# A change to a kernel

A Trainium2 kernel in raw Bass. Each change is traced through the code before it is run; then its result is given, and at the end why.

## The inputs

The reference program's inputs, by name, type and shape:

~~~text
x: float32 [4, 256, 256]
itok_BxS_13_99985: int32 [4, 256]
ctx_2048: float32 [4, 256, 256]
L0_attn_W_in: float32 [1344, 256]
L0_attn_conv_w: float32 [768, 4]
L0_attn_dt_bias: float32 [64]
L0_attn_A_log: float32 [64]
L0_attn_D: float32 [64]
L0_attn_norm_w: float32 [512]
L0_attn_W_out: float32 [256, 512]
L0_ffn_conv_w: float32 [256, 2]
L0_ffn_Wq: float32 [256, 128]
L0_ffn_Wk: float32 [256, 128]
L0_ffn_Wv: float32 [256, 256]
L0_ffn_Wg: float32 [256, 256]
L0_ffn_router_w: float32 [16, 16, 2]
L0_ffn_Wout: float32 [256, 256]
~~~

## The kernel

This version passes the check below. Parts that the changes do not touch are left out, as marked.

~~~python
from contextlib import ExitStack
import concourse.bass as bass
from concourse import mybir
ALU = mybir.AluOpType
ACT = mybir.ActivationFunctionType
F32 = mybir.dt.float32
I32 = mybir.dt.int32
BF16 = mybir.dt.bfloat16
AX_X = mybir.AxisListType.X
P = 128
B, L, D = 4, 256, 256
C = L // P
KD = D // P
HID, H, PH, N = 512, 64, 8, 128
# ... lines 15 to 20 left out
QH, QK, QV = 16, 8, 16
DK, DV = 128, 256
PAIR_AT = [sum(B - d for d in range(lag)) for lag in range(B)]
# ... lines 24 to 33 left out
USES = [NL, NL + 1]
NU = sum(USES)
SUMMED = [n - NL + 1 for n in USES]
NTERM = NU + C
def shape_constants():
# ... lines 39 to 42 left out
    for s, (lv, i) in enumerate(SRC):
# ... lines 44 to 47 left out
    for lv, (par, blk) in enumerate(LEVELS):
# ... lines 49 to 54 left out
    inv_freq = (1.0 / np.float32(10000.0) ** (np.arange(0, QK, 2, dtype=np.float32) / np.float32(QK))).astype(np.float32)
    ang = np.arange(B, dtype=np.float32)[:, None] * inv_freq[None, :]
    cos, sin = np.cos(ang), np.sin(ang)
    rot = np.zeros((P, C, B, 2, QK), np.float32)
    rot[:, :, :, 0] = np.concatenate([cos, cos], 1)
    rot[:, :, :, 1] = np.concatenate([-sin, sin], 1)
    sign = np.ones((P, 1), np.float32)
    sign[P // 2:] = -1.0
    return {"decay_masks": decay.reshape(P, -1), "cb_masks": cb.reshape(P, -1), "ident": ident,
            "rot": rot.reshape(P, -1), "sign": sign}
def decoder_layer(nc, t, out):
    ctx = ExitStack()
    with ctx:
        def sb(name, shape, dt=F32):
            return ctx.enter_context(nc.sbuf_tensor(name, shape, dt))
        def sem(name):
            return ctx.enter_context(nc.semaphore(name))
        PS = ctx.enter_context(nc.psum_tensor("PS", [P, 8, 512], F32))
        x_all = sb("x_all", [P, C * B, D])
        w_out = sb("w_out", [P, MZ, D])
        conv_w = sb("conv_w", [P, MX, 4])
        norm_w = sb("norm_w", [P, MZ])
        d_bc = sb("d_bc", [P, H])
        dt_bias = sb("dt_bias", [P, 1])
        a_log = sb("a_log", [P, 1])
        sign = sb("sign", [P, 1])
        ident = sb("ident_sb", [P, P])
        decay_m = sb("decay_m", [P, NSLOT + 1, P])
        cb_m = sb("cb_m", [P, NL, P])
        ctxw = sb("ctxw", [P, E, KD, D])
# ... lines 85 to 90 stand in the diff
        st = sb("st", [P, B * C, 6])
        mv = sb("mv", [P, B * C, 2])
        ve = sb("ve", [P, B * C])
        rs = sb("rs", [P, B * C])
        mhalf = sb("mhalf", [P, B * C])
        eps_col = sb("eps_col", [P, 1])
        ones = sb("ones", [P, 1])
        avec = sb("avec", [P, 1])
        zT_all = sb("zT_all", [P, MZ, B * L])
        xs_all = sb("xs_all", [P, B * C, HID])
        cb_all = sb("cb_all", [P, B, C + 1, P])
        dtok_all = sb("dtok_all", [P, B * C, P])
        ARENA = 28100
        arena = sb("arena", [P, ARENA])
        def places(region, at, *shapes):
            views = []
            for shape in shapes:
                size = 1
                for n in shape:
                    size *= n
                assert at + size <= region.shape[1]
                v = region[:, at:at + size]
                names = "abcde"[:len(shape)]
                if len(shape) > 1:
                    v = v.rearrange(f"p ({' '.join(names)}) -> p {' '.join(names)}",
                                    **dict(zip(names[1:], shape[1:])))
                views.append(v)
                at += size
            return views
        hT_all, acc, xc, dt_raw, sp1, sp2 = places(
            arena, 0, (KD, B * L), (MX, L), (MX, L), (B * L,), (B * L,), (B * L,))
        ex_all, src = places(arena, 0, (B, NSLOT, C, H), (C, NS, HID))
        CHUNKS = B * NSLOT * C * H + C * NS * HID
        cbm, junk, xsd, srcx, coefd, yzT, sq, cbd, ms, rms, term = places(
            arena, CHUNKS, (C, NL + 1, P), (C, P), (C, HID), (HID,), (C, H), (C, MZ, P), (C, MZ, P),
            (C,), (C,), (C,), (NTERM, HID))
        h_sb, ids_f, ge_f, w_in = places(arena, CHUNKS, (2, C, D), (B * L,), (3, B * L // 2), (KD, WIN))
# ... lines 128 to 142 stand in the diff
        def before(b, per, k):
            return per * b + k
        sems = {}
        def counted(name, per):
            sems[name] = (sem(name), per)
            return sems[name][0]
        in_x = [sem(f"in_x{c}") for c in range(C)]
        in_ident, in_dt, in_w1, in_small, in_const, in_ids, in_late = (sem(n) for n in
            ("in_ident", "in_dt", "in_w1", "in_small", "in_const", "in_ids", "in_late"))
# ... lines 152 to 205 left out
        x2_ready = counted("x2_ready", 1)
        set3 = sem("set3")
        ln3 = counted("ln3", 5)
        rs3_ready = counted("rs3_ready", 1)
        pm_far_ready = counted("pm_far_ready", 1)
        h3_ready = counted("h3_ready", 1)
        h3T_ps = counted("h3T_ps", 1)
        h3T_sb = counted("h3T_sb", 1)
        conv3 = counted("conv3", 2)
# ... lines 215 to 223 stand in the diff
        oc_ready, osq_ready, ocg_ready, hvar_ready, dev_ready, og_ready = (sem(n) for n in
            ("oc_ready", "osq_ready", "ocg_ready", "hvar_ready", "dev_ready", "og_ready"))
        ogT_ps, ogT_sb, o3_ps, out_ready = (sem(n) for n in ("ogT_ps", "ogT_sb", "o3_ps", "out_ready"))
# ... lines 227 to 232 stand in the diff
            body(0, first=True, last=False)
            with eng.Fori(1, B - 1) as b:
                body(b, first=False, last=False)
            body(B - 1, first=False, last=True)
        def tok(ap, b):
            return ap[..., bass.ts(b, L)]
        def heads(ap):
            return ap.rearrange("p (h d) -> p h d", d=PH)
        def over_head(ap):
            return ap.unsqueeze(2).broadcast_to([P, H, PH])
# ... lines 243 to 249 left out
        def terms(c):
            at = sum(USES[:c]) + c
            return [*range(at, at + USES[c] + 1)]
        block = ctx.enter_context(nc.Block())
        @block.sync
        def _(sp):
# ... lines 256 to 269 left out
            sp.dma_start(decay_m[:, :, :], t["decay_masks"].rearrange("p (s j) -> p s j", j=P)).then_inc(in_const, 16)
            sp.dma_start(cb_m[:, :, :], t["cb_masks"].rearrange("p (s j) -> p s j", j=P)).then_inc(in_const, 16)
# ... lines 272 to 275 left out
            sp.dma_start(w3[:, :, :], t["w3"].rearrange("(k p) n -> p k n", p=P)).then_inc(in_late, 16)
            sp.dma_start(conv3_w[:, :, :], t["conv3_w"].rearrange("(k p) w -> p k w", p=P)).then_inc(in_late, 16)
            sp.dma_start(rw[:, :, :, :], t["router_w"].partition_broadcast(P)).then_inc(in_late, 16)
            sp.dma_start(w_out3[:, :, :], t["w_out3"].rearrange("(k p) n -> p k n", p=P)).then_inc(in_late, 16)
            sp.dma_start(rot[:, :, :, :], t["rot"].rearrange("p (i s d) -> p i s d", i=C * B, s=2)).then_inc(in_late, 16)
            for c in range(C):
                for i in range(2):
                    sp.wait_ge(out_ready, 2 * c + i + 1)
                    slots = slice(c * B + 2 * i, c * B + 2 * i + 2)
# ... lines 285 to 288 left out
        def _(pe):
            for name in ("hT_ps", "xbc_ps", "z_ps", "tok_ps", "ex_ps", "p_ps", "yT_ps", "o1_ps",
                         "h2T_ps", "s_ps", "y2_ps", "h3T_ps", "pr_ps"):
                pe.sem_inc(*sems[name])
            pe.wait_ge(in_ident, 16)
            with pe.Fori(0, B // 2) as pair:
                for i in range(2):
                    pe.wait_ge(hT_sb, before(pair, 2, i + 1))
# ... lines 297 to 310 left out
            def xbc_product(b):
                for q in range(MX // 2):
                    pe.wait_ge(taps, before(b, 18, 6 * q + 6))
# ... lines 314 to 319 left out
            def z_product(b):
                pe.wait_ge(z_sb, before(b, 1, 1))
# ... lines 322 to 326 left out
            def by_token(b):
                pe.wait_ge(tok_sb, before(b, 3, 3))
# ... lines 329 to 353 left out
            def exponents(b):
                pe.wait_ge(ex_sb, before(b, 2, 2))
# ... lines 356 to 365 left out
            def product(b, c, u, lv):
                if u < 2:
                    pe.wait_ge(p_taken, before(b, NU, NU - 1 + u))
# ... lines 369 to 386 left out
            def sum_terms(b, c):
                pe.wait_ge(p_taken, after(b, NU, sum(USES[:c + 1])))
                pe.wait_ge(summed, after(b, sum(SUMMED), sum(SUMMED[:c + 1])))
                pe.wait_ge(yz_ready, after(b, C, c) if c else before(b, C, C))
# ... lines 391 to 399 left out
            def project(b, c):
                pe.wait_ge(yz_ready, after(b, C, c + 1))
                pe.wait_ge(x1_ready, after(b, C, c) if c else before(b, C, C))
# ... lines 403 to 409 left out
            def expert_transpose(j):
                pe.wait_ge(hm_ready, before(j, 1, 1))
# ... lines 412 to 417 left out
            def chunks(b, first, last):
                for c in range(C):
# ... lines 420 to 422 left out
                    for j, lv in enumerate(levels_of(c)):
                        product(b, c, sum(USES[:c]) + j, lv)
                        if not (first and c == 0) and j == 1:
                            sum_terms(*gate)
                        if c == 0 and j == 1 and not last:
                            exponents(b + 1)
                        if not (first and c == 0):
# ... lines 430 to 433 left out
                        if last and c and j == 1:
                            pe.wait_ge(ex_sb, after(B - 1, 2, 2))
                            expert_transpose(0)
            pe.wait_ge(in_const, 32)
# ... lines 438 to 446 left out
            def up(b, m):
                pe.wait_ge(hm_ready, after(b, 1, 1))
                pe.wait_ge(p_ready, before(b, 1, 1))
# ... lines 450 to 455 left out
            def down(b):
                pe.wait_ge(pm_ready, after(b, 1, 1))
                pe.wait_ge(pm_far_ready, after(b, 1, 1))
                pe.wait_ge(x2_ready, before(b, 1, 1))
# ... lines 460 to 465 left out
            def retention_transpose(b):
                pe.wait_ge(h3T_sb, before(b, 1, 1))
                pe.wait_ge(h3_ready, after(b, 1, 1))
                for c in range(2):
                    for k in range(KD):
                        mm = pe.transpose(PS[:, 3, (c * KD + k) * P:(c * KD + k + 1) * P],
                                          h3[:, c, k * P:(k + 1) * P], ident[:, :])
                mm.then_inc(h3T_ps, 1)
# ... lines 474 to 482 stand in the diff
                for c in range(2):
                    for k in range(KD):
                        mm = pe.matmul(PS[:, 6, c * DV:(c + 1) * DV], xc3[:, c, k, :],
                                       w3[:, k, 2 * DK + DV:], start=(k == 0), stop=(k == KD - 1))
                mm.then_inc(pr_ps, 1)
            def experts(b, first, last):
                up(b, 0)
                if first:
# ... lines 491 to 494 left out
                if not first:
                    queries_values(b - 1)
                    if not last:
                        output_gates(b - 1)
                if not last:
                    expert_transpose(b + 1)
                if first:
# ... lines 502 to 504 left out
                if last:
                    output_gates(b - 1)
            passes(pe, experts)
            retention_transpose(B - 1)
# ... lines 509 to 514 stand in the diff
                    if c:
                        pe.wait_ge(ogT_sb, i + 1)
                    for b in range(2):
                        for k in range(KD):
                            col = (b * KD + k) * P
                            mm = pe.transpose(PS[:, i, col:col + P],
                                              og[:, c, 2 * i * DV + col:2 * i * DV + col + P], ident[:, :])
                    mm.then_inc(ogT_ps, 1)
                if c:
                    pe.wait_ge(pr_sb, after(B - 1, 3, 3))
# ... lines 525 to 532 left out
        def _(act):
            for name in ("hT_sb", "tap3", "z_sb", "xc_ready", "tok_sb", "ex_sb", "sq_ready", "diag_sum", "seam_ready",
                         "sg_ready", "h3T_sb", "xc3_ready", "pr_sb"):
# ... lines 536 to 538 left out
            with act.Fori(0, B // 2) as pair:
                for i in range(2):
                    act.wait_ge(hT_ps, after(pair, 2, i + 1))
                    act.wait_ge(in_ident, 16)
                    act.activation(hT_all[:, :, bass.ds((2 * pair + i) * L, L)],
# ... lines 544 to 556 left out
            def copy_by_token(b):
                for c in range(C):
                    act.wait_ge(tok_ps, after(b, 3, c + 1))
                    act.wait_ge(in_w1, 32)
                    act.activation(xs_all[:, b * C + c, :], PS[:, 7 - c, :], ACT.Copy).then_inc(tok_sb, 1)
# ... lines 562 to 565 left out
            def in_projection(b, first, last):
                for q in range(MX // 2):
                    act.wait_ge(xbc_ps, after(b, 3, q + 1))
                    act.wait_ge(xc_ready, before(b, 3, q + 1))
                    for m in range(2):
                        ins = act.activation(acc[:, 2 * q + m, :], PS[:, 2 + q, m * L:(m + 1) * L], ACT.Identity,
                                             scale=conv_w[:, 2 * q + m, 3:4])
                    ins.then_inc(tap3, 1)
# ... lines 574 to 579 left out
                act.wait_ge(tok_ps, before(b, 3, 3))
# ... lines 581 to 599 left out
            def squares(b, c):
                act.wait_ge(o1_ps, before(b, C, c + 1))
                act.wait_ge(yz_ready, after(b, C, c + 1))
                act.activation(sq[:, c, :, :], yzT[:, c, :, :], ACT.Square).then_inc(sq_ready, 1)
            def seam_copy(b):
                act.wait_ge(p_taken, before(b, NU, USES[0] + 1))
                act.wait_ge(in_w1, 32)
                act.activation(cbm[:, 1, NL, :], cb_all[:, b, C, :], ACT.Copy).then_inc(seam_ready, 1)
            def diagonal(b, c):
                act.wait_ge(coef_ready, before(b, C, c + 1))
                act.wait_ge(diag_ready, after(b, C, c + 1))
                act.activation(junk[:, c, :], junk[:, c, :], ACT.Copy, accum_out=cbd[:, c:c + 1]).then_inc(diag_sum, 1)
            def chunks(b, first, last):
                seam_copy(b)
                if not first:
                    squares(b - 1, 1)
                if not last:
# ... lines 617 to 619 left out
                if not last:
# ... lines 621 to 627 left out
            def expert_silu(b):
                act.wait_ge(p_ready, before(b, 1, 1))
# ... lines 630 to 632 left out
            def retention_silu(j):
                act.wait_ge(pr_ps, before(j, 2, 2))
                act.wait_ge(conv3, after(j, 2, 2))
                act.activation(xc3[:, :, :, :], cacc[:, :, :, :], ACT.Silu).then_inc(xc3_ready, 1)
                act.wait_ge(in_late, 96)
                act.activation(h3_prev[:, prev_slot(j) + 1, :, :],
                               PS[:, 3, KD * P:].rearrange("p (k t) -> p k t", k=KD), ACT.Copy).then_inc(h3T_sb, 1)
            def retention_parts(j):
                act.wait_ge(rot_ready, before(j, 2, 2))
                act.wait_ge(pr_ps, after(j, 2, 1))
                act.activation(qk[:, :, 0:DK], PS[:, 4:6, 0:DK], ACT.Silu)
                act.activation(qk[:, :, DK:2 * DK], PS[:, 4:6, DK:2 * DK], ACT.Copy).then_inc(pr_sb, 1)
                act.activation(v_all[:, bass.ds(2 * j, 2), :], PS[:, 4:6, 2 * DK:2 * DK + DV], ACT.Copy)\
                   .then_inc(pr_sb, 1)
                act.wait_ge(pr_ps, after(j, 2, 2))
# ... lines 648 to 660 stand in the diff
                    act.activation(ogT[:, c, 2 * i:2 * i + 2, :, :].rearrange("p b k t -> p (b k t)"), PS[:, i, :],
                                   ACT.Copy).then_inc(ogT_sb, 1)
            def head_deviations(c):
                act.wait_ge(hvar_ready, c + 1)
                act.activation(dev[:, c, :], var[:, c, :], ACT.Sqrt, scale=1.0 / QV, bias=eps_col[:, :])\
                   .then_inc(dev_ready, 1)
            def experts(b, first, last):
                if not first:
                    retention_silu(b - 1)
                expert_silu(b)
                if last:
                    scores(0)
                if not first:
# ... lines 674 to 680 left out
            scores(1)
            copy_ogT(0)
            head_squares(1)
            head_deviations(1)
            copy_ogT(1)
# ... lines 686 to 692 stand in the diff
            pool.wait_ge(var_ready, 1)
            pool.wait_ge(pool_setup, 1)
            pool.tensor_tensor(rs[:, :], ve[:, :], mhalf[:, :], ALU.pow).then_inc(rstd_ready, 1)
            pool.wait_ge(in_ids, 32)
# ... lines 697 to 700 left out
            pool.tensor_scalar(mask[:, 0, :], ge[:, 0, :], -1.0, 1.0, ALU.mult, ALU.add)
            for i in range(1, E - 1):
                pool.tensor_tensor(mask[:, i, :], ge[:, i - 1, :], ge[:, i, :], ALU.subtract)
            pool.tensor_copy(mask[:, E - 1, :], ge[:, E - 2, :]).then_inc(masks_ready, 1)
            pool.wait_ge(masks_ready, 1)
            pool.wait_ge(in_const, 32)
            pool.wait_ge(tok_sb, after(0, 3, 3))
            def masked_products(b, c):
                pool.wait_ge(p_taken, before(b, NU, sum(USES[:c + 1])))
                pool.wait_ge(diag_sum, before(b, C, c + 1))
                pool.wait_ge(in_const, 32)
                pool.tensor_tensor(cbm[:, c, 0:NL:NL - 1, :], cb_m[:, 0:NL:NL - 1, :],
                                   cb_all[:, b, c, :].unsqueeze(1).broadcast_to([P, 2, P]), ALU.mult)
                for lv in range(1, NL - 1):
                    four = dict(i=4, r=LEVELS[lv][1])
                    ins = pool.tensor_tensor(cbm[:, c, lv, :].rearrange("p (i q r) -> p i q r", **four),
                                             cb_m[:, lv, :].rearrange("p (i q r) -> p i q r", **four),
                                             by_block(cb_all[:, b, c, :], lv), ALU.mult)
                ins.then_inc(cbm_ready, 1)
                pool.tensor_tensor(junk[:, c, :], cb_all[:, b, c, :], ident[:, :], ALU.mult).then_inc(diag_ready, 1)
            def first_sources(b, c):
                pool.wait_ge(ex_sb, after(b, 2, 1))
                pool.wait_ge(xsd_ready, after(b, C, c + 1))
                pool.wait_ge(in_const, 32)
                for s in range(BY_POOL):
                    ins = pool.tensor_tensor(heads(src[:, c, s, :]), heads(xsd[:, c, :]),
                                             over_head(ex_all[:, b, s, c, :]), ALU.mult)
                    if s in (2, BY_POOL - 1):
                        ins.then_inc(src0_ready, 1)
            def add_term(b, c, j):
                own, n = terms(c)[0], sum(SUMMED[:c]) + j
# ... lines 732 to 736 left out
                pool.tensor_tensor(term[:, own, :], term[:, own, :], term[:, terms(c)[1 + j], :], ALU.add)\
# ... lines 738 to 744 left out
            def chunks(b, first, last):
                for c in range(C):
                    behind = (b, 0) if c else (b - 1, 1)
                    ahead = (b + 1, 0) if c else (b, 1)
                    if not (last and c):
                        masked_products(*ahead)
                    add_term(b, c, 0)
                    if not (last and c):
                        first_sources(*ahead)
                    if last and c == 0:
# ... lines 755 to 757 left out
                    if not (first and c == 0):
# ... lines 759 to 765 left out
            def retention_rstd(j):
                pool.wait_ge(ln3, after(j, 5, 5))
                pool.tensor_tensor(rs3[:, :], ve3[:, :], mhalf[:, 0:2], ALU.pow).then_inc(rs3_ready, 1)
            def mask_products(j):
                pool.wait_ge(y2_ps, before(j, 1, 1))
                pool.wait_ge(p_ready, after(j, 1, 1))
                pool.wait_ge(in_const, 32)
                for e in range(E // 2, E):
# ... lines 774 to 803 stand in the diff
                    pool.tensor_tensor(pv[:, c, at * DV:(at + n) * DV].rearrange("p (h d) -> p h d", d=QV),
                                       v_all[:, c * B:c * B + n, :].rearrange("p b (h d) -> p (b h) d", d=QV),
                                       wl[:, c, at * QH:(at + n) * QH].unsqueeze(2).broadcast_to([P, n * QH, QV]),
                                       ALU.mult).then_inc(pv_pool, 1)
                pool.wait_ge(pv_pool, 2 * (c + 1))
                far, near = PAIR_AT[B - 1] * DV, (PAIR_AT[B - 2] + 1) * DV
                pool.tensor_tensor(pv[:, c, near:near + DV], pv[:, c, near:near + DV], pv[:, c, far:far + DV], ALU.add)\
# ... lines 811 to 820 stand in the diff
                if not first:
                    retention_rstd(b - 1)
                if last:
                    own_position(0)
                mask_products(b)
                if first:
                    inverse_rms(B - 1, 1)
                if last:
                    far_values(0)
# ... lines 830 to 839 stand in the diff
        @block.vector
# ... lines 841 to 847 stand in the diff
                dve.wait_ge(in_x[i // B], 16)
                dve.bn_stats(st[:, i, :], x_all[:, i, :]).then_inc(v_setup, 1)
            for i in range(B * C):
                dve.wait_ge(v_setup, i + 1)
                ins = dve.bn_aggr(mv[:, i, :], st[:, i, :])
            ins.then_inc(v_setup, 1)
            dve.wait_ge(v_setup, B * C + 1)
            dve.tensor_scalar(ve[:, :], mv[:, :, 1], EPS, None, ALU.add).then_inc(var_ready, 1)
            dve.wait_ge(rstd_ready, 1)
            with dve.Fori(0, B // 2) as pair:
                for i in range(2):
                    dve.wait_ge(hT_ps, before(pair, 2, i + 1))
                    for c in range(C):
                        x = 2 * pair + (i + c * B)
                        ins = dve.tensor_scalar(h_sb[:, i, c, :], x_all[:, x, :], mv[:, x, 0:1], rs[:, bass.ds(x, 1)],
                                                ALU.subtract, ALU.mult)
                    ins.then_inc(h_ready, 1)
            dve.wait_ge(in_dt, 64)
            for i in range(2):
                dve.wait_ge(dt_ps, i + 1)
                dve.wait_ge(sp_act, i + 1)
                dve.tensor_scalar(dt_raw[:, i * 2 * L:(i + 1) * 2 * L], PS[:, i, :], dt_bias[:, :], 0.0,
                                  ALU.add, ALU.max).then_inc(sp_dve, 1)
# ... lines 871 to 873 left out
            dve.tensor_tensor(dt_raw[:, :], dt_raw[:, :], sp1[:, :], ALU.add).then_inc(sp_dve, 1)
# ... lines 875 to 877 left out
            with dve.Fori(0, B) as b:
                for q in range(MX // 2):
                    dve.wait_ge(tap3, after(b, 3, q + 1))
                    for tap in range(1, 4):
                        for m in range(2):
# ... lines 883 to 885 left out
                            dve.scalar_tensor_tensor(acc[:, 2 * q + m, tap:], PS[:, 2 + q, m * L:(m + 1) * L - tap],
                                                     conv_w[:, 2 * q + m, 3 - tap:4 - tap], acc[:, 2 * q + m, tap:],
                                                     ALU.mult, ALU.add).then_inc(taps, 1)
            dve.wait_ge(in_small, 48)
            for m in range(MZ):
                ins = dve.tensor_scalar(w_out[:, m, :], w_out[:, m, :], norm_w[:, m:m + 1], None, ALU.mult)
            ins.then_inc(w_out_ready, 1)
            dve.wait_ge(masks_ready, 1)
            dve.wait_ge(dtok_sb, 1)
            def dt_xs(b, c):
                i = b * C + c
                dve.wait_ge(src0_ready, before(b, 4, 2 * c + 2))
                dve.tensor_tensor(heads(xsd[:, c, :]), heads(xs_all[:, i, :]), over_head(dtok_all[:, i, 0:H]),
                                  ALU.mult).then_inc(xsd_ready, 1)
            def decayed(b, c, slots):
                dve.wait_ge(xsd_ready, after(b, C, c + 1))
                dve.wait_ge(ex_sb, after(b, 2, 2 if slots[-1] >= EARLY else 1))
                for s in slots:
                    ins = dve.tensor_tensor(heads(src[:, c, s, :]), heads(xsd[:, c, :]),
                                            over_head(ex_all[:, b, s, c, :]), ALU.mult)
                    if s == NS - 1:
                        ins.then_inc(src1_ready, 1)
# ... lines 908 to 912 left out
            def own_factor(b, c):
                dve.wait_ge(diag_sum, after(b, C, c + 1))
                dve.scalar_tensor_tensor(coefd[:, c, :], dtok_all[:, b * C + c, 0:H], cbd[:, c:c + 1], d_bc[:, :],
                                         ALU.mult, ALU.add).then_inc(coef_ready, 1)
            def own_term(b, c):
                dve.wait_ge(yT_ps, before(b, C, c + 1))
# ... lines 919 to 928 left out
            def gate(b, c):
                dve.wait_ge(o1_ps, before(b, C, c + 1))
                dve.wait_ge(yT_ps, after(b, C, c + 1))
                dve.tensor_tensor(yzT[:, c, :, :], PS[:, 6, :].rearrange("p (m t) -> p m t", m=MZ),
                                  zT_all[:, :, bass.ds((b * C + c) * P, P)], ALU.mult).then_inc(yz_ready, 1)
# ... lines 934 to 937 left out
            def residual(b, c):
                i = b + c * B
                dve.wait_ge(rms_ready, after(b, C, c + 1))
                dve.scalar_tensor_tensor(x_all[:, i, :], PS[:, 7, 0:D], rms[:, c:c + 1], x_all[:, i, :],
                                         ALU.mult, ALU.add).then_inc(x1_ready, 1)
            def statistics(b, chain, stats, moments, v_eps):
# ... lines 944 to 950 left out
                dve.tensor_tensor(v_eps[:, :], moments[:, :, 1], v_eps[:, :], ALU.add).then_inc(chain, 1)
            def normalise(b, rstd_done, moments, rstd, done, dst):
                dve.wait_ge(rstd_done, after(b, 1, 1))
                for c in range(C):
                    ins = dve.tensor_scalar(dst[:, c, :], x_all[:, b * C + c, :], moments[:, c, 0:1], rstd[:, c:c + 1],
                                            ALU.subtract, ALU.mult)
                ins.then_inc(done, 1)
            def mask_tokens(b):
                dve.wait_ge(h2T_ps, after(b, 1, 1))
                for e in range(E):
                    ins = dve.tensor_tensor(hm[:, e, :, :], PS[:, 0, :].rearrange("p (k t) -> p k t", k=KD),
                                            mask[:, e, bass.ts(b, L)].unsqueeze(1).broadcast_to([P, KD, L]), ALU.mult)
                ins.then_inc(hm_ready, 1)
            def chunks(b, first, last):
                for c in range(C):
# ... lines 966 to 968 left out
                    for j, lv in enumerate(steps):
# ... lines 970 to 975 left out
                        if not (last and c):
# ... lines 977 to 987 left out
                        if not (first and c == 0) and j == 3:
                            residual(*behind)
                        if last:
# ... lines 991 to 1002 left out
            def gate_up(b):
                dve.wait_ge(pm_far_ready, before(b, 1, 1))
# ... lines 1005 to 1007 left out
                dve.wait_ge(y2_ps, before(b, 1, 1))
                dve.wait_ge(p_ready, after(b, 1, 1))
                for e in range(E // 2):
                    ins = dve.tensor_tensor(pm[:, e, :, :], p[:, :, :],
                                            mask[:, e, bass.ts(b, L)].unsqueeze(1).broadcast_to([P, KD, L]), ALU.mult)
                ins.then_inc(pm_ready, 1)
            def expert_residual(b):
                dve.wait_ge(y2_ps, after(b, 1, 1))
                dve.tensor_tensor(x_all[:, bass.ts(b, C), :], PS[:, 2, :].rearrange("p (c n) -> p c n", c=C),
                                  x_all[:, bass.ts(b, C), :], ALU.add).then_inc(x2_ready, 1)
            def convolve(j):
                now = PS[:, 3, :].rearrange("p (i k t) -> p i k t", i=2, k=KD)
                dve.wait_ge(h3T_sb, before(j, 1, 1))
                dve.wait_ge(h3T_ps, after(j, 1, 1))
                for k in range(KD):
                    ins = dve.tensor_scalar(cacc[:, :, k, :], now[:, :, k, :], conv3_w[:, k, 1:2], None, ALU.mult)
                ins.then_inc(conv3, 1)
                dve.wait_ge(conv3, after(j, 2, 1))
                for i in range(2):
                    for k in range(KD):
                        prev = now[:, 0, k, :] if i else h3_prev[:, prev_slot(j), k, :]
                        ins = dve.scalar_tensor_tensor(cacc[:, i, k, :], prev, conv3_w[:, k, 0:1], cacc[:, i, k, :],
# ... lines 1030 to 1041 stand in the diff
                ins.then_inc(chain3, 1)
                dve.wait_ge(chain3, n_links[0])
            def by_head(ap, width):
                return ap.rearrange("p (h d) -> p h d", d=width)
            def by_slot(ap, width):
# ... lines 1047 to 1055 stand in the diff
                    at, n = PAIR_AT[lag], B - lag
                    dve.tensor_tensor(eq[:, c, at * QH:(at + n) * QH], ind[:, c, lag * QH:], ind[:, c, 0:n * QH],
                                      ALU.is_equal)
                link(dve.memset(cnt[:, c, :], 1.0))
                for lag in range(1, B):
                    at, n = PAIR_AT[lag], B - lag
                    link(dve.tensor_tensor(cnt[:, c, lag * QH:], cnt[:, c, lag * QH:], eq[:, c, at * QH:(at + n) * QH],
                                           ALU.add))
                link(dve.reciprocal(sc[:, c, :], cnt[:, c, :]))
                scale = float(QK) ** -0.5
                dve.wait_ge(th_ready, c + 1)
# ... lines 1067 to 1072 stand in the diff
                    ins = dve.tensor_tensor(prod[:, c, at * DK:(at + n) * DK].rearrange("p (b n) -> p b n", b=n),
                                            q_all[:, s0 + lag:s0 + B, :], k_all[:, s0:s0 + n, :], ALU.mult)
                link(ins)
                own = B * QH
                dve.tensor_reduce(wl[:, c, own:], by_head(prod[:, c, B * DK:], QK), AX_X, ALU.add)
                dve.wait_ge(prod0_ready, c + 1)
                link(dve.tensor_reduce(wl[:, c, 0:own], by_head(prod[:, c, 0:B * DK], QK), AX_X, ALU.add))
                link(dve.tensor_tensor(wl[:, c, own:], wl[:, c, own:], eq[:, c, own:], ALU.mult))
                for lag in reversed(range(B)):
                    at, n = PAIR_AT[lag], B - lag
                    ins = dve.tensor_tensor(wl[:, c, at * QH:(at + n) * QH], wl[:, c, at * QH:(at + n) * QH],
                                            sc[:, c, lag * QH:], ALU.mult)
                ins.then_inc(wl_ready, 1)
# ... lines 1086 to 1107 stand in the diff
                    dve.wait_ge(osq_ready, 2 * c + i + 1)
                    ins = dve.tensor_reduce(v[:, 2 * i * QH:(2 * i + 2) * QH], by_head(osq[:, c, two_positions(i)], QV), AX_X,
                                            ALU.add)
# ... lines 1111 to 1117 stand in the diff
                        .then_inc(og_ready, 1)
            def retention_residual(c):
                for i in range(2):
                    dve.wait_ge(o3_ps, 2 * c + i + 1)
                    rows = x_all[:, c * B + 2 * i:c * B + 2 * i + 2, :]
                    dve.tensor_tensor(rows, PS[:, OUT_BANKS[c][i], :].rearrange("p (b n) -> p b n", n=D), rows,
                                      ALU.add).then_inc(out_ready, 1)
            def experts(b, first, last):
                if first:
                    dve.wait_ge(x1_ready, after(B - 1, C, 1))
                if not last:
                    statistics(b + 1, ln2, st2, mv2, ve2)
                    normalise(b + 1, rs2_ready, mv2, rs2, h2_ready, h2)
                if not first:
                    expert_residual(b - 1)
                    dve.wait_ge(x2_ready, after(b - 1, 1, 1))
                    dve.memset(ve3[:, :], 0.0)
                    statistics(b - 1, ln3, st3, mv3, ve3)
                    normalise(b - 1, rs3_ready, mv3, rs3, h3_ready, h3)
                if not first:
                    convolve(b - 1)
                gate_up(b)
# ... lines 1140 to 1145 stand in the diff
                if first:
# ... lines 1147 to 1160 stand in the diff
            expert_residual(B - 1)
            dve.wait_ge(x2_ready, after(B - 1, 1, 1))
            statistics(B - 1, ln3, st3, mv3, ve3)
# ... lines 1164 to 1183 stand in the diff
    "norm_w": (HID,), "w_out": (HID, D), "ids": (B, L), "ctxT": (E, D, D), "w3": (D, 2 * DK + 2 * DV),
    "conv3_w": (D, 2), "router_w": (QH, QV, 2), "w_out3": (D, D),
}
def kernel(x, itok_BxS_13_99985, ctx_2048, L0_attn_W_in, L0_attn_conv_w, L0_attn_dt_bias, L0_attn_A_log, L0_attn_D,
           L0_attn_norm_w, L0_attn_W_out, L0_ffn_conv_w, L0_ffn_Wq, L0_ffn_Wk, L0_ffn_Wv, L0_ffn_Wg,
# ... lines 1189 to 1195 left out
    arrays = {
# ... lines 1197 to 1201 left out
        "w3": np.concatenate([np.asarray(w) for w in (L0_ffn_Wq, L0_ffn_Wk, L0_ffn_Wv, L0_ffn_Wg)], 1),
# ... lines 1203 to 1205 left out
    assert all(arrays[k].shape == s for k, s in _INS.items())
# ... lines 1207 to 1214 left out
~~~

## The check

Each version is built for the chip and then run in the instruction-level simulator with its race detector on. The run must end, and the outputs must be finite and agree with the reference within bounds. A version can fail by a data race, a semaphore race, a deadlock, NaN or inf, wrong values, a read of memory that it has not written, or a refusal by the build. The simulator fills memory that was never written with NaN and refuses most reads of bytes that still belong to an earlier tile. The race detector takes semaphore waits and drains, with what follows from them, as order. Queue order serves between TensorE's matmuls and transposes, except in the row-tile case below; on another engine it does not order a compute instruction's write after an earlier compute instruction's read, whatever the distance. It also counts as data races, when nothing orders them, two engines on one PSUM bank and 32-partition quadrant, reads included; two matmuls from different row tiles of one tiling mode into one bank and quadrant; and two Pool instructions in which different Q7 cores both read or both write the same 16 partitions, the cores being counted from each operand's start partition. A wait on an engine's compute instruction covers its earlier compute instructions. Most reads of SBUF or PSUM bytes last written under another tensor's name are refused, padding included.

## Change 1, to the kernel above

~~~diff
--- before.py
+++ after.py
@@ -85,6 +85,7 @@
         w3 = sb("w3", [P, KD, 2 * DK + 2 * DV])
         conv3_w = sb("conv3_w", [P, KD, 2])
         rw = sb("rw", [P, QH, QV, 2])
+        w_route = sb("w_route", [P, KD, QH])
         w_out3 = sb("w_out3", [P, KD, D])
         rot = sb("rot_sb", [P, C * B, 2, QK])
         mask = sb("mask", [P, E, B * L], BF16)
@@ -128,15 +129,15 @@
         ids = ids_f.bitcast(I32)
         ge = ge_f.bitcast(BF16)
         (h2, hm, st2, mv2, ve2, rs2, st3, mv3, ve3, rs3, q_all, k_all, v_all, g_all, delta, rwd, h3, sg, p,
-         h3_prev, cacc, xc3, qk, ra, rb, vr, prod, pv, wl, eq, ind, th, cnt, sc, mu, var, rsh, dev, osq) = places(
+         h3_prev, cacc, xc3, qk, ra, rb, wv_part, wv_mean, prod, pv, wl, eq, ind, th, cnt, sc, var, rsh, dev, osq) = places(
             arena, 0, (2, D), (E, KD, L), (2, 6), (2, 2), (2,), (2,), (2, 6), (2, 2), (2,), (2,),
             (C * B, DK), (C * B, DK), (C * B, DV), (C * B, DV), (C * B, QH), (DV,), (2, D), (KD, L), (KD, L),
-            (C * 3, KD, P), (2, KD, P), (2, KD, P), (2, 2 * DK), (2, 2 * DK), (2, 2 * DK), (2, DV),
+            (C * 3, KD, P), (2, KD, P), (2, KD, P), (2, 2 * DK), (2, 2 * DK), (2, 2 * DK), (KD, DV), (KD, QH),
             (C, NPAIR * DK), (C, NPAIR * DV), (C, NPAIR * QH), (C, NPAIR * QH), (C, B * QH), (C, B * QH),
-            (C, B * QH), (C, B * QH), (C, B * QH), (C, B * QH), (C, B * QH), (C, B * QH), (C, B * DV))
+            (C, B * QH), (C, B * QH), (C, B * QH), (C, B * QH), (C, B * QH), (C, B * DV))
         assert 2 * D + E * KD * L + 64 <= 2 * NSLOT * C * H
         pm, ogT = places(zT_all.rearrange("p m t -> p (m t)"), 0, (E, KD, L), (C, B, KD, P))
-        oc, og = places(xs_all.rearrange("p i n -> p (i n)"), 0, (C, B * DV), (C, B * DV))
+        og, = places(xs_all.rearrange("p i n -> p (i n)"), 0, (C, B * DV))
         OUT_BANKS = ((2, 7), (3, 4))
         def after(b, per, k):
             return per * (b + 1) + k
@@ -215,9 +216,10 @@
         xc3_ready = counted("xc3_ready", 1)
         pr_ps = counted("pr_ps", 2)
         pr_sb = counted("pr_sb", 3)
-        rot_parts = counted("rot_parts", 3)
+        rot_same = counted("rot_same", 1)
+        rot_cross = counted("rot_cross", 1)
         rot_ready = counted("rot_ready", 2)
-        dl_ready = counted("dl_ready", 2)
+        dl_ready = counted("dl_ready", 1)
         th_ready, prod0_ready, wl_ready, pv_pool, pv_far = (sem(n) for n in
             ("th_ready", "prod0_ready", "wl_ready", "pv_pool", "pv_far"))
         chain3 = sem("chain3")
@@ -227,6 +229,10 @@
         stored = sem("stored")
         def prev_slot(j):
             return j + (j // 2 if isinstance(j, int) else 0)
+        def by_rotated(ap):
+            return ap.rearrange("p i (h d) -> p i h d", d=QK)
+        def rotation(j, part, a, z):
+            return rot[:, bass.ds(2 * j, 2), part, a:z].unsqueeze(2).broadcast_to([P, 2, 2 * QH, z - a])
         def two_positions(i):
             return slice(2 * i * DV, (2 * i + 2) * DV)
         def passes(eng, body):
@@ -474,9 +480,15 @@
             def queries_values(b):
                 pe.wait_ge(xc3_ready, after(b, 1, 1))
                 pe.wait_ge(pr_sb, before(b, 3, 3))
+                pe.wait_ge(dl_ready, before(b, 1, 1))
+                pe.wait_ge(set3, 6)
                 for c in range(2):
                     for k in range(KD):
-                        mm = pe.matmul(PS[:, 4 + c, :], xc3[:, c, k, :], w3[:, k, 0:2 * DK + DV],
+                        pe.matmul(PS[:, 4 + c, :], xc3[:, c, k, :], w3[:, k, 0:2 * DK + DV],
+                                  start=(k == 0), stop=(k == KD - 1))
+                for c in range(2):
+                    for k in range(KD):
+                        mm = pe.matmul(PS[:, 7, c * QH:(c + 1) * QH], xc3[:, c, k, :], w_route[:, k, :],
                                        start=(k == 0), stop=(k == KD - 1))
                 mm.then_inc(pr_ps, 1)
             def output_gates(b):
@@ -509,6 +521,7 @@
             queries_values(B - 1)
             output_gates(B - 1)
             pe.wait_ge(x2_ready, after(B - 1, 1, 1))
+            pe.wait_ge(dl_ready, after(B - 1, 1, 1))
             for c in range(C):
                 for i in range(2):
                     pe.wait_ge(og_ready, 2 * c + i + 1)
@@ -648,13 +661,14 @@
                 act.activation(g_all[:, bass.ds(2 * j, 2), :], PS[:, 6, :].rearrange("p (i n) -> p i n", i=2), ACT.Silu)\
                    .then_inc(pr_sb, 1)
             def scores(c):
-                act.wait_ge(dl_ready, after(2 * c + 1, 2, 2))
+                act.wait_ge(dl_ready, after(2 * c + 1, 1, 1))
                 act.activation(th[:, c, :], delta[:, c * B:(c + 1) * B, :].rearrange("p b h -> p (b h)"), ACT.Tanh,
                                scale=0.5).then_inc(th_ready, 1)
             def head_squares(c):
                 for i in range(2):
                     act.wait_ge(oc_ready, 2 * c + i + 1)
-                    act.activation(osq[:, c, two_positions(i)], oc[:, c, two_positions(i)], ACT.Square).then_inc(osq_ready, 1)
+                    act.activation(osq[:, c, two_positions(i)], pv[:, c, two_positions(i)], ACT.Square)\
+                       .then_inc(osq_ready, 1)
             def copy_ogT(c):
                 for i in range(2):
                     act.wait_ge(ogT_ps, 2 * c + i + 1)
@@ -686,7 +700,7 @@
         @block.gpsimd
         def _(pool):
             for name in ("cbm_ready", "src0_ready", "summed", "diag_ready", "rms_ready", "rs2_ready", "rs3_ready", "pm_far_ready",
-                         "rot_parts", "rot_ready"):
+                         "rot_cross"):
                 pool.sem_inc(*sems[name])
             pool.memset(mhalf[:, :], -0.5).then_inc(pool_setup, 1)
             pool.memset(eps_col[:, :], EPS).then_inc(eps_set, 1)
@@ -774,30 +788,20 @@
                     ins = pool.tensor_tensor(pm[:, e, :, :], p[:, :, :],
                                              mask[:, e, bass.ts(j, L)].unsqueeze(1).broadcast_to([P, KD, L]), ALU.mult)
                 ins.then_inc(pm_far_ready, 1)
-            def rotate(j):
-                half = QK // 2
-                qkh, rah, rbh = (z.rearrange("p i (h d) -> p i h d", d=QK) for z in (qk, ra, rb))
-                def table(part, a, z):
-                    return rot[:, bass.ds(2 * j, 2), part, a:z].unsqueeze(2).broadcast_to([P, 2, 2 * QH, z - a])
+            def rotate_across(j):
                 pool.wait_ge(pr_sb, after(j, 3, 1))
                 pool.wait_ge(in_const, 32)
-                pool.tensor_tensor(rah, qkh, table(0, 0, QK), ALU.mult).then_inc(rot_parts, 1)
-                pool.tensor_tensor(rbh[:, :, :, 0:half], qkh[:, :, :, half:QK], table(1, 0, half),
-                                   ALU.mult).then_inc(rot_parts, 1)
-                pool.tensor_tensor(rbh[:, :, :, half:QK], qkh[:, :, :, 0:half], table(1, half, QK),
-                                   ALU.mult).then_inc(rot_parts, 1)
-                pool.wait_ge(rot_parts, after(j, 3, 3))
-                pool.wait_ge(in_const, 32)
-                pool.tensor_tensor(q_all[:, bass.ds(2 * j, 2), :], ra[:, :, 0:DK], rb[:, :, 0:DK], ALU.add)\
-                    .then_inc(rot_ready, 1)
-                pool.tensor_tensor(k_all[:, bass.ds(2 * j, 2), :], ra[:, :, DK:2 * DK], rb[:, :, DK:2 * DK], ALU.add)\
-                    .then_inc(rot_ready, 1)
+                for a, z, other in ((0, QK // 2, QK // 2), (QK // 2, QK, 0)):
+                    ins = pool.tensor_tensor(by_rotated(rb)[:, :, :, a:z],
+                                             by_rotated(qk)[:, :, :, other:other + QK // 2], rotation(j, 1, a, z), ALU.mult)
+                ins.then_inc(rot_cross, 1)
             def own_position(c):
                 pool.wait_ge(rot_ready, after(2 * c + 1, 2, 2))
                 pool.tensor_tensor(prod[:, c, 0:B * DK].rearrange("p (b n) -> p b n", b=B),
                                    q_all[:, c * B:(c + 1) * B, :], k_all[:, c * B:(c + 1) * B, :], ALU.mult)\
                     .then_inc(prod0_ready, 1)
             def far_values(c):
+                pool.wait_ge(pr_sb, after(2 * c + 1, 3, 2))
                 pool.wait_ge(wl_ready, c + 1)
                 for lag in (B - 1, B - 2):
                     at, n = PAIR_AT[lag], B - lag
@@ -811,10 +815,11 @@
                     .then_inc(pv_far, 1)
             def gated(c):
                 pool.wait_ge(pr_sb, after(2 * c + 1, 3, 3))
-                pool.wait_ge(oc_ready, 2 * c + 2)
-                pool.tensor_tensor(og[:, c, :], oc[:, c, :],
-                                   g_all[:, c * B:(c + 1) * B, :].rearrange("p b n -> p (b n)"), ALU.mult)\
-                    .then_inc(ocg_ready, 1)
+                for i in range(2):
+                    pool.wait_ge(oc_ready, 2 * c + i + 1)
+                    pool.tensor_tensor(og[:, c, two_positions(i)], pv[:, c, two_positions(i)],
+                                       g_all[:, c * B + 2 * i:c * B + 2 * i + 2, :].rearrange("p b n -> p (b n)"),
+                                       ALU.mult).then_inc(ocg_ready, 1)
             def experts(b, first, last):
                 if not last:
                     expert_rstd(b + 1)
@@ -830,10 +835,10 @@
                 if last:
                     retention_rstd(B - 1)
                 if not first:
-                    rotate(b - 1)
+                    rotate_across(b - 1)
             passes(pool, experts)
             gated(0)
-            rotate(B - 1)
+            rotate_across(B - 1)
             own_position(1)
             far_values(1)
             gated(1)
@@ -841,7 +846,7 @@
         def _(dve):
             for name in ("h_ready", "taps", "xsd_ready", "src1_ready", "srcx_ready", "coef_ready", "own_ready", "p_taken",
                          "yz_ready", "ms_ready", "x1_ready", "ln2", "h2_ready", "hm_ready", "p_ready", "pm_ready",
-                         "x2_ready", "ln3", "h3_ready", "conv3", "dl_ready"):
+                         "x2_ready", "ln3", "h3_ready", "conv3", "dl_ready", "rot_same", "rot_ready"):
                 dve.sem_inc(*sems[name])
             dve.memset(ones[:, :], 1.0)
             for i in range(B * C):
@@ -1030,12 +1035,35 @@
                                                        ALU.mult, ALU.add)
                 ins.then_inc(conv3, 1)
             def route(j):
-                dve.wait_ge(pr_sb, after(j, 3, 2))
-                dve.tensor_tensor(vr[:, :, :], v_all[:, bass.ds(2 * j, 2), :], rwd.unsqueeze(1).broadcast_to([P, 2, DV]),
-                                  ALU.mult).then_inc(dl_ready, 1)
-                dve.wait_ge(dl_ready, after(j, 2, 1))
-                dve.tensor_reduce(delta[:, bass.ds(2 * j, 2), :], vr.rearrange("p i (h d) -> p i h d", d=QV), AX_X,
-                                  ALU.add).then_inc(dl_ready, 1)
+                dve.wait_ge(pr_ps, after(j, 2, 1))
+                dve.tensor_copy(delta[:, bass.ds(2 * j, 2), :], PS[:, 7, 0:2 * QH].rearrange("p (i h) -> p i h", i=2))\
+                   .then_inc(dl_ready, 1)
+            def rotate_same(j):
+                dve.wait_ge(pr_sb, after(j, 3, 1))
+                dve.tensor_tensor(by_rotated(ra), by_rotated(qk), rotation(j, 0, 0, QK), ALU.mult).then_inc(rot_same, 1)
+            def rotated(j):
+                dve.wait_ge(rot_same, after(j, 1, 1))
+                dve.wait_ge(rot_cross, after(j, 1, 1))
+                for part, dst in enumerate((q_all, k_all)):
+                    own = slice(part * DK, (part + 1) * DK)
+                    dve.tensor_tensor(dst[:, bass.ds(2 * j, 2), :], ra[:, :, own], rb[:, :, own], ALU.add)\
+                       .then_inc(rot_ready, 1)
+            def router_and_values():
+                wv = w3[:, :, 2 * DK:2 * DK + DV]
+                dve.tensor_tensor(rwd.rearrange("p (h d) -> p h d", h=QH), rw[:, :, :, 1], rw[:, :, :, 0],
+                                  ALU.subtract).then_inc(set3, 1)
+                dve.wait_ge(set3, 1)
+                dve.tensor_tensor(wv_part, wv, rwd.unsqueeze(1).broadcast_to([P, KD, DV]), ALU.mult).then_inc(set3, 1)
+                for k in range(KD):
+                    ins = dve.tensor_reduce(wv_mean[:, k, :], by_head(wv[:, k, :], QV), AX_X, ALU.add)
+                ins.then_inc(set3, 1)
+                dve.wait_ge(set3, 3)
+                for k in range(KD):
+                    ins = dve.tensor_reduce(w_route[:, k, :], by_head(wv_part[:, k, :], QV), AX_X, ALU.add)
+                ins.then_inc(set3, 1)
+                for k in range(KD):
+                    dve.scalar_tensor_tensor(by_head(wv[:, k, :], QV), over(wv_mean[:, k, :], QH, QV), -1.0 / QV,
+                                             by_head(wv[:, k, :], QV), ALU.mult, ALU.add).then_inc(set3, 1)
             n_links = [0]
             def link(ins):
                 n_links[0] += 1
@@ -1047,9 +1075,8 @@
                 return ap.rearrange("p b (h d) -> p (b h) d", d=width)
             def over(ap, n, width):
                 return ap.unsqueeze(2).broadcast_to([P, n, width])
-            def pair_weights(c):
+            def choices(c):
                 s0 = c * B
-                dve.wait_ge(dl_ready, after(2 * c + 1, 2, 2))
                 link(dve.tensor_scalar(ind[:, c, :], delta[:, s0:s0 + B, :].rearrange("p b h -> p (b h)"), 0.0, None,
                                        ALU.is_gt))
                 for lag in range(1, B):
@@ -1067,6 +1094,8 @@
                 link(dve.scalar_tensor_tensor(th[:, c, :], th[:, c, :], -1.0, th[:, c, :], ALU.mult, ALU.max))
                 link(dve.tensor_scalar(th[:, c, :], th[:, c, :], 0.5 * scale, 0.5 * scale, ALU.mult, ALU.add))
                 link(dve.tensor_tensor(sc[:, c, :], sc[:, c, :], th[:, c, :], ALU.mult))
+            def pair_weights(c):
+                s0 = c * B
                 dve.wait_ge(rot_ready, after(2 * c + 1, 2, 2))
                 for lag in range(1, B):
                     at, n = PAIR_AT[lag], B - lag
@@ -1086,22 +1115,18 @@
                 dve.wait_ge(wl_ready, c + 1)
             def weigh(c, lag):
                 s0, at, n = c * B, PAIR_AT[lag], B - lag
+                dve.wait_ge(pr_sb, after(2 * c + 1, 3, 2))
                 link(dve.tensor_tensor(by_head(pv[:, c, at * DV:(at + n) * DV], QV),
                                        by_slot(v_all[:, s0:s0 + n, :], QV),
                                        over(wl[:, c, at * QH:(at + n) * QH], n * QH, QV), ALU.mult))
             def sum_values(c, lag):
+                assert B == 4
                 at, n = PAIR_AT[lag], B - lag
                 if lag == B - 2:
                     dve.wait_ge(pv_far, c + 1)
-                link(dve.tensor_tensor(pv[:, c, lag * DV:B * DV], pv[:, c, lag * DV:B * DV],
-                                       pv[:, c, at * DV:(at + n) * DV], ALU.add))
-            def centre(c):
-                o = by_head(pv[:, c, 0:B * DV], QV)
-                link(dve.tensor_reduce(mu[:, c, :], o, AX_X, ALU.add))
-                for i in range(2):
-                    hs = slice(2 * i * QH, (2 * i + 2) * QH)
-                    dve.scalar_tensor_tensor(by_head(oc[:, c, two_positions(i)], QV), over(mu[:, c, hs], 2 * QH, QV), -1.0 / QV,
-                                             o[:, hs, :], ALU.mult, ALU.add).then_inc(oc_ready, 1)
+                dve.tensor_tensor(pv[:, c, lag * DV:B * DV], pv[:, c, lag * DV:B * DV],
+                                  pv[:, c, at * DV:(at + n) * DV], ALU.add).then_inc(oc_ready, 1)
+                dve.wait_ge(oc_ready, 2 * c + lag)
             def scale_heads(c):
                 v, r = var[:, c, :], rsh[:, c, :]
                 for i in range(2):
@@ -1111,7 +1136,7 @@
                 ins.then_inc(hvar_ready, 1)
                 dve.wait_ge(dev_ready, c + 1)
                 link(dve.reciprocal(r, dev[:, c, :]))
-                dve.wait_ge(ocg_ready, c + 1)
+                dve.wait_ge(ocg_ready, 2 * c + 2)
                 for i in range(2):
                     part = by_head(og[:, c, two_positions(i)], QV)
                     dve.tensor_tensor(part, part, over(r[:, 2 * i * QH:(2 * i + 2) * QH], 2 * QH, QV), ALU.mult)\
@@ -1140,6 +1165,7 @@
                 if first:
                     mean_square(B - 1, 1)
                 if last:
+                    choices(0)
                     pair_weights(0)
                 if not last:
                     mask_tokens(b + 1)
@@ -1147,14 +1173,14 @@
                     residual(B - 1, 1)
                     for c in range(C):
                         dve.memset(h3_prev[:, 3 * c, :, :], 0.0)
-                    dve.tensor_tensor(rwd.rearrange("p (h d) -> p h d", h=QH), rw[:, :, :, 1], rw[:, :, :, 0],
-                                      ALU.subtract).then_inc(set3, 1)
-                    dve.wait_ge(set3, 1)
+                    router_and_values()
                     dve.wait_ge(x1_ready, after(B - 1, C, C))
-                elif last:
-                    weigh(0, 0)
                 else:
+                    if last:
+                        weigh(0, 0)
                     route(b - 1)
+                    rotate_same(b - 1)
+                    rotated(b - 1)
             gate(B - 1, 1)
             dve.wait_ge(in_late, 96)
             passes(dve, experts)
@@ -1164,20 +1190,20 @@
             normalise(B - 1, rs3_ready, mv3, rs3, h3_ready, h3)
             weigh(0, 1)
             convolve(B - 1)
-            route(B - 2)
             sum_values(0, 1)
             sum_values(0, 2)
-            centre(0)
             scale_heads(0)
             route(B - 1)
+            rotate_same(B - 1)
+            choices(1)
+            rotated(B - 1)
             pair_weights(1)
             weigh(1, 0)
             weigh(1, 1)
             sum_values(1, 1)
             sum_values(1, 2)
-            centre(1)
+            scale_heads(1)
             retention_residual(0)
-            scale_heads(1)
             retention_residual(1)
 _INS = {
     "x": (B, L, D), "w_in": (D, WIN), "conv_w": (MX * P, 4), "dt_bias": (P, 1), "a_log": (P, 1), "d": (H,),
~~~

### Trace

1. The hunks in order.
 - New SBUF `w_route` [P, KD, QH].
 - Arena: `vr` and `mu` go; `wv_part` and `wv_mean` come; `oc` is dropped from `xs_all`, and `og` moves to its start.
 - Semaphores: `rot_parts` becomes `rot_same` and `rot_cross`; `dl_ready` goes from 2 to 1 per pass.
 - Helpers `by_rotated` and `rotation` are added.
 - PE: `queries_values` waits on `dl_ready` and `set3`, and adds products into bank 7. The tail waits on `dl_ready`.
 - ACT: `scores` has a new count; `head_squares` reads `pv`.
 - Pool: only the crossed rotation remains; `far_values` gains a `pr_sb` wait; `gated` works in halves.
 - DVE: `route` copies bank 7; `rotate_same`, `rotated` and `router_and_values` are new. `pair_weights` is split into `choices` and `pair_weights`, and the `dl_ready` wait is removed. `sum_values` increments `oc_ready`; `centre` goes; pass and tail order change.

2. Arena. Taking E = 4 and NPAIR = 10, the views reach `delta` at 8744..8872, `rb` at 14248..14760, `wv_part` at 14760..15272 and `wv_mean` up to 15304. `prod` ends at 17864, `pv` at 22984 and `osq` at 26568, under 28100. `wv_part` has the size and place of the old `vr`. Its new first write is in expert pass 0, after `residual(B - 1, 1)`, which waits on `rms_ready` at the end of the last chunk's chain. The exact CHUNKS offset depends on omitted constants; no printed line shows a live reader there.

3. `router_and_values`. `set3` runs as follows: subtract 1, `wv_part` 2, the last `wv_mean` reduce 3, the last `w_route` reduce 4, the two centring writes 5 and 6. `wait_ge(set3, 1)` closes the read of `rwd`. `wait_ge(set3, 3)` closes the reads of `wv_part` and `wv_mean`, and also the write into `w3` after both of its readers. PE waits for exactly 6, so `w_route` and the centred `w3` are complete. The value columns are 2*DK..2*DK+DV = 256..512, matching QH*QV = 256.

4. Do the values survive? The router delta is the sum over channels of v times the weight difference, so moving it into `w_route` from the uncentred weights is the same linear map. Subtracting each head's mean in the weights centres v per head, and weighted sums of centred heads stay centred. The mathematics holds.

5. Bank 7. For j = 0, PE needs `dl_ready` >= 1, met by the DVE pre-increment. For j = 1 it needs 2, after `route(0)`; for j = 3 it needs 4, after `route(2)`. `route(j)` waits `pr_ps` >= after(j, 2, 1), raised by the last bank 7 matmul, which covers the earlier ones. The second c group uses disjoint columns; its `start` clears bits and not data, as the Trainium skill's PSUM page states. The output products later reuse bank 7 behind `pe.wait_ge(dl_ready, after(B - 1, 1, 1))` = 5. Ordered.

6. Rotation. ACT writes `qk` and raises `pr_sb`; DVE writes `ra`, Pool writes `rb`. `rotated(j)` waits for both `rot_same` and `rot_cross`, then raises `rot_ready` twice. ACT waits `rot_ready` before(j, 2, 2) before the next `qk`, so both readers of the old `qk` are finished. The next writes of `ra` and `rb` wait for `pr_sb` of that next `qk`, which sits after the reads in `rotated`. Two Pool writes fill disjoint halves of `rb` on the same partitions and the same cores. Closed.

7. `sum_values`. For c = 0, lag 1 raises `oc_ready` to 1 and DVE waits for 1; lag 2 waits `pv_far`, raises it to 2 and waits for 2. For c = 1 the values are 3 and 4. After lag 1, positions 0 and 1 are final, because lag 2 writes only 2*DV onward. ACT and Pool may therefore read half 0 at the first count. `ocg_ready` reaches 2 and 4, matching 2 * c + 2.

8. Does the moved order deadlock? In the last pass `choices(0)` needs `scores(0)`, which waits for `dl_ready` = after(1, 1, 1) = 3: pre-increment plus `route(0)` and `route(1)`. Those ran in passes 1 and 2. `route(2)` runs later in the last pass and gives 4, which `queries_values(3)` needs. `scale_heads(0)` precedes `route(3)` and needs ACT's head work for c = 0, whose call site is among omitted lines; no cycle is visible.

9. What replaces the removed `dve.wait_ge(dl_ready, after(2 * c + 1, 2, 2))` before `ind` is computed from `delta`? For c = 0, `delta[:, 0:4]` was last written by `route(1)` in pass 2. After it came `rotate_same(1)`, and then `rotated(1)` waited for `rot_same` after(1, 1, 1). A wait on that later DVE instruction covers `route(1)`, so `choices(0)` is ordered.

10. For c = 1 the tail reads `route(B - 1)`, `rotate_same(B - 1)`, `choices(1)`, `rotated(B - 1)`. `route(3)` writes `delta[:, 6:8, :]` by `tensor_copy` and raises `dl_ready` to 5. `rotate_same(3)` waits `pr_sb` >= after(3, 3, 1) = 13 and raises `rot_same`. `choices(1)` then issues `tensor_scalar(ind[:, 1, :], delta[:, 4:8, :] ...)` with no wait in front; `link` waits on `chain3` only after the instruction.

11. Could the `pr_sb` wait carry the order through ACT? That increment comes from the `qk` Copy, which waits `rot_ready` before(3, 2, 2) and `pr_ps` after(3, 2, 1). The latter is raised by PE before `route(3)` can start. Neither depends on the completion of `route(3)`. The `rot_same` wait that served c = 0 is in `rotated(3)`, after `choices(1)`. ACT's `scores(1)` waits on `dl_ready`, but its `th_ready` is awaited only later in `choices`.

12. Does queue order serve here? The Trainium skill's VectorE page says the DRAIN does not make a same-engine read-after-write safe. It reports that an intervening DVE op removed the stale read on silicon, yet the check's detector credits waits and drains, not distance. The write of `delta[:, 6:8]` and its read are therefore unordered.

13. Weighing. The other new accesses close on counts. The gap on `delta` in the tail is present on every schedule, since no semaphore path links `route(3)` to `choices(1)`. The data in the simulator may well be right, so the report is expected from the race detector: a DVE write against a DVE read of `delta`. The remaining doubt is whether the detector accepts a read after write in one queue.

Verdict before the run: it fails with a data race (chance of passing: 13 in 100).

### Result

The version deadlocked.

~~~text
DeadlockException: Deadlock detected!
simulate(): machine quiescent with 28 timeline(s) still parked — deadlock:
  core 0 I-1475: parked on SemWait { wait: SyncWait { sync_type: semaphore, id: 173, ant_name: Some("conv3"), wait_mode: sem_ge_imm, wait_value: Some(10), wait_reg: None }, receive_overhead_ns: 8 }
  core 0 I-1860: parked on SemWait { wait: SyncWait { sync_type: semaphore, id: 167, ant_name: Some("ln3"), wait_mode: sem_ge_imm, wait_value: Some(25), wait_reg: None }, receive_overhead_ns: 35 }
  core 0 I-2928: parked on SemWait { wait: SyncWait { sync_type: semaphore, id: 178, ant_name: Some("rot_cross"), wait_mode: sem_ge_imm, wait_value: Some(4), wait_reg: None }, receive_overhead_ns: 7 }
[cut]
~~~

## Trying a fix

The printed part of the cut message shows `rot_cross` at 4, `ln3` at 25 and `conv3` at 10. The first is after(2, 1, 1): the vector engine stands in `rotated(2)`, called in the last pass. The second is after(3, 5, 5): Pool stands in `retention_rstd(3)`, which precedes `rotate_across(2)`. Its count comes from `statistics(B - 1, ...)`, behind `rotated(2)`: a cycle. `retention_silu(3)` at `conv3` only follows. The change set it off by making the vector engine wait inside the pass for Pool's rotation. Pool must rotate before that wait; swapping its two calls keeps the new vector order. Separately, steps 10 to 12 hold: `choices(1)` reads `delta` unordered after `route(3)`, so the dropped `dl_ready` wait returns with the new count.

~~~diff
--- before.py
+++ after.py
@@ -833,8 +833,8 @@
                 if last:
                     far_values(0)
+                if not first:
+                    rotate_across(b - 1)
                 if last:
                     retention_rstd(B - 1)
-                if not first:
-                    rotate_across(b - 1)
             passes(pool, experts)
             gated(0)
@@ -1077,4 +1077,5 @@
                 return ap.unsqueeze(2).broadcast_to([P, n, width])
             def choices(c):
+                dve.wait_ge(dl_ready, after(2 * c + 1, 1, 1))
                 s0 = c * B
                 link(dve.tensor_scalar(ind[:, c, :], delta[:, s0:s0 + B, :].rearrange("p b h -> p (b h)"), 0.0, None,
~~~

`rotated(2)` was reached past `rotate_same(2)`, so `pr_sb` already stands at the count that `rotate_across(2)` needs. After the swap Pool raises `rot_cross` to 4, the vector engine goes on to `statistics(3)`, and `ln3` reaches 25. The restored wait asks for 3 and 5, which `route(1)` and `route(3)` supply before it. No storage changes. The remaining risk is an arena overlap or a call order in left-out lines, which the deadlock could have hidden. Chance of passing: 85 in 100.

The patched version passed the check.

The run confirms that the patched version finishes and passes; it was not run on a chip. The swap cures the deadlock and keeps the split rotation. "Pool must rotate before that wait" is too strong: the vector engine could instead take `rotated(2)` after `statistics(B - 1, ...)` in the tail. The `dl_ready` wait, never tested alone, closes the gap for c = 1; for c = 0 it repeats an order that step 9 already found.

## Why change 1 failed

The rule comes from the code: each queue issues in order and stops at an unmet wait, so every wait must be raised by something that does not stand behind it. Before the change the same Pool order was harmless: the whole rotation ran on Pool, and DVE first needed j = 2's result in the tail, after its statistics. A chip would hang too, because the cycle is in the program's own semaphores.

The trace in hindsight. Step 8 went wrong. It asked about deadlock, followed only `dl_ready` and the head work, and ended "no cycle is visible". Step 6 noted that `rotated(j)` waits for `rot_cross`, but checked data order alone and never placed the producer in Pool's queue. The printed code held both halves: the order of Pool's last two calls in the pass, and the tail's statistics after `passes(dve, experts)`.

Steps 10 to 13 named a missing wait between `route(3)` and `choices(1)`, and the patched version supplies one. Whether the detector would report the gap was not run: the deadlock stopped the program first. The stated check takes semaphore waits and drains as order, and lets queue order serve between TensorE's matmuls and transposes, except in the row-tile case, so step 12's reading has support there; it does not name a same-queue read after write on another engine outright. The VectorE page of the Trainium skill says that the DRAIN does not make a same-engine read after write safe, but in its measurement one intervening DVE op removed the stale read, and `rotate_same(3)` stands between the two here. Step 13's "The other new accesses close on counts" speaks of data order, and the patched version keeps those accesses; the step left unasked whether every wait can be met, so the verdict named the wrong kind of failure.

To carry over. When work in one queue is split so that a second engine now waits for its half, list what the producing queue waits for anywhere before that half. Check that none of it needs the consumer to get past its new wait, directly or through another engine, above all in a peeled last pass.
